# Two perceiver layers: context cross-attention, self-attention, masked feed-forward, gated experts

A Trainium2 kernel in raw Bass, and a series of changes to it. Each change is traced through the code, then its result is given.

Part one attends 32 batches of 64 tokens to 1601 keys. Each batch runs 26 score units, two per 128-key tile, while the keys, chunk maxima and shift of the next batch are prepared in the gaps. The tensor engine alternates s_bank for scores, accumulates values in v_bank and reuses w_bank for turned keys, queries, sums, spread, projection and shift rows. The scalar engine takes exponentials and copies, the vector engine does rope, maxima and normalising, Pool adds probabilities, and every hand-over is a counted semaphore. Fold prepares weights and normalised rows, and part two runs five sublayers over four token groups, two groups per trip, with x_new counting finished sublayers.

## The inputs

The reference program's inputs, by name, type and shape:

~~~text
x: float32 [32, 64, 256]
ctx_512: float32 [32, 1601, 64]
L0_xattn_Wq: float32 [2048, 256]
L0_xattn_w_kc_q: float32 [16, 128, 192]
L0_xattn_w_kc_kv: float32 [16, 128, 64]
L0_xattn_W_qr: float32 [16, 192, 64]
L0_xattn_W_kr: float32 [16, 64, 64]
L0_xattn_Wo: float32 [256, 2048]
L0_attn_w_qkv: float32 [768, 256]
L0_attn_b_qkv: float32 [768]
L0_attn_w_out: float32 [256, 256]
L0_attn_b_out: float32 [256]
L0_ffn_Wr: float32 [16, 256]
L0_ffn_br: float32 [16]
L0_ffn_W1: float32 [1024, 256]
L0_ffn_W2: float32 [256, 1024]
L1_xattn_Wq: float32 [256, 256]
L1_xattn_Wkv_expand: float32 [512, 64]
L1_xattn_Wout: float32 [256, 256]
L1_attn_Wq: float32 [256, 2048]
L1_attn_bq: float32 [2048]
L1_attn_Wk: float32 [256, 128]
L1_attn_bk: float32 [128]
L1_attn_Wv: float32 [256, 128]
L1_attn_bv: float32 [128]
L1_attn_Wo: float32 [2048, 256]
L1_attn_bo: float32 [256]
L1_ffn_Wr: float32 [256, 8]
L1_ffn_We: float32 [8, 256, 256]
L1_ffn_be: float32 [8, 256]
~~~

## The kernel

This version passes the check below. Parts that the changes do not touch are left out, as marked.

~~~python
from contextlib import ExitStack
import concourse.bass as bass
from concourse import mybir
ALU = mybir.AluOpType
ACT = mybir.ActivationFunctionType
AX = mybir.AxisListType
F32 = mybir.dt.float32
F16 = mybir.dt.float16
I32 = mybir.dt.int32
P = 128
B, S, D = 32, 64, 256
L, DC = 1601, 64
H = 16
TOK = B * S
NT = TOK // P
KT = -(-L // P)
KEYS = KT * P
FULL_P = L // KT
QC = H * S
HH = H // 2
UNITS = 2 * KT
CH = 416
NCH = KEYS // CH
QT = QC // P
MAXES = QT * NCH
MR = 3
RING = 7
GT = 4
NG = NT // GT
GTOK = GT * P
EPS = 1e-5
FIRST_U = (6, 7)
LAST_U = 20
TURN_U = (2, 3)
SUMS_U, SPREAD_U, OUT_U = 8, 12, 16
SHIFT_U = 22
SHIFT_BY_DVE = 1
HOLD_U = 0
SLOTS = [[(u, place) for u in range(FIRST_U[j], LAST_U + 1) for place in range(2) if place == 0 or u % 2 == 1] for j in range(2)]
def chunks_in(j, u, place):
    return [n for n in range(MAXES) if SLOTS[j][n * len(SLOTS[j]) // MAXES] == (u, place)]
class Steps:
    def __init__(self, engine, sem, base=0):
        self.engine, self.sem, self.base, self.n = engine, sem, base, 0
    def then(self, instruction, passed=None):
        instruction.then_inc(self.sem, 1)
        self.n += 1
        self.engine.wait_ge(self.sem, self.base + self.n)
        if passed:
            self.engine.sem_inc(passed, 1)
LN_STEPS = 14
def layernorm_rows(dve, steps, x_tiles, out_tiles, stats, mv, half_var, root, work, passed=None):
    n = len(x_tiles)
    for t in range(n - 1):
        dve.bn_stats(stats[:, t, :], x_tiles[t])
    steps.then(dve.bn_stats(stats[:, n - 1, :], x_tiles[n - 1]), passed)
    for t in range(n - 1):
        dve.bn_aggr(mv[:, t, :], stats[:, t, :])
    steps.then(dve.bn_aggr(mv[:, n - 1, :], stats[:, n - 1, :]))
    v = mv[:, 0:n, 1]
    dve.tensor_scalar(half_var[:, 0:n], v, EPS, -0.5, ALU.add, ALU.mult)
    steps.then(dve.tensor_scalar(work[:, 0:n], v, EPS, None, ALU.add))
    steps.then(dve.tensor_scalar(root[:, 0:n].bitcast(I32), work[:, 0:n].bitcast(I32), 1, None, ALU.logical_shift_right))
    steps.then(dve.tensor_scalar(root[:, 0:n].bitcast(I32), root[:, 0:n].bitcast(I32), -1.0, float(0x5F3759DF), ALU.mult, ALU.add))
    for _ in range(3):
        steps.then(dve.tensor_tensor(work[:, 0:n], root[:, 0:n], root[:, 0:n], ALU.mult))
        steps.then(dve.tensor_tensor(work[:, 0:n], work[:, 0:n], half_var[:, 0:n], ALU.mult))
        steps.then(dve.scalar_tensor_tensor(out=root[:, 0:n], in0=work[:, 0:n], scalar=1.5, in1=root[:, 0:n], op0=ALU.add, op1=ALU.mult))
    for t in range(n):
        last = dve.tensor_scalar(out_tiles[t], x_tiles[t], mv[:, t, 0:1], root[:, t:t + 1], ALU.subtract, ALU.mult)
    return last
def part_one(nc, a, x_res, ident, own, own_in):
    with ExitStack() as ctx:
        def sb(name, shape, dt=F32):
            return ctx.enter_context(nc.sbuf_tensor(name, shape, dt))
        def sem(name):
            return ctx.enter_context(nc.semaphore(name))
# ... lines 78 to 121 left out
        s_bank = [ctx.enter_context(nc.psum_tensor(f"s_bank{k}", [P, 512], F32)) for k in range(2)]
        m_bank = [ctx.enter_context(nc.psum_tensor(f"m_bank{k}", [P, 512], F32)) for k in range(MR)]
        v_bank = ctx.enter_context(nc.psum_tensor("v_bank", [P, 512], F32))
        w_bank = [ctx.enter_context(nc.psum_tensor(f"w_bank{k}", [P, 512], F32)) for k in range(2)]
# ... lines 126 to 134 left out
        key_low = sem("key_low")
        chunk_ready = sem("chunk_ready")
        chunk_max = sem("chunk_max")
        max_steps = sem("max_steps")
        shift_known = sem("shift_known")
        shift_ready = sem("shift_ready")
        shift_placed = [sem(f"shift_placed{c}") for c in range(2)]
        score_ready = sem("score_ready")
        exp_done = sem("exp_done")
        value_done = sem("value_done")
        held_done = sem("held_done")
        sum_added = sem("sum_added")
        sum_ready = sem("sum_ready")
# ... lines 148 to 154 left out
        block = ctx.enter_context(nc.Block())
        def walk(engine, first, step):
            first()
            step(0, True, False)
            with engine.Fori(1, NT - 1) as i:
                step(i, False, False)
            step(NT - 1, False, True)
        @block.sync
        def _(sp):
            def step(i, is_first, is_last):
                for j in range(2):
                    if not is_last:
                        sp.wait_ge(rope_done, 2 * i + j + 1)
                        load(sp, 2 * i + j + 2, j)
            load_own(sp, a, own, own_in)
            walk(sp, lambda: None, step)
            sp.wait_ge(own_in, 16 * len(OWN))
        @block.gpsimd
        def _(pool):
            def step(i, is_first, is_last):
                for j in range(2):
                    b = 2 * i + j
                    for k in range(1, KT):
                        pool.wait_ge(exp_done, UNITS * b + 2 * k + 2)
                        if k == 1:
                            if not is_first:
                                pool.wait_ge(sum_ready, b - 1)
                            before = probs[0]
                        else:
                            pool.wait_ge(sum_added, (KT - 1) * b + k - 1)
                            before = sums[j]
                        pool.tensor_tensor(sums[j][:, :, :], before[:, :, :], probs[k % RING][:, :, :], ALU.add).then_inc(sum_added, 1)
            walk(pool, lambda: None, step)
        def shift_copy(engine, b, j, c):
            engine.wait_ge(shift_ready, 2 * b + c + 1)
            dst, src = q_shift[j][DC:DC + 2, 8 * c:8 * c + 8, :].rearrange("p h s -> p (h s)"), w_bank[c][0:2, :]
            op = engine.activation(dst, src, ACT.Copy) if c < 2 - SHIFT_BY_DVE else engine.tensor_copy(dst, src)
            op.then_inc(shift_placed[c], 1)
        @block.scalar
        def _(act):
            def query_copy(tile):
                for piece in range(2):
                    act.wait_ge(query_ready, 2 * tile + piece + 1)
                    if not (isinstance(tile, int) and tile == 0):
                        act.wait_ge(stacked, 2 * tile)
                    act.activation(q_hi[:, 4 * piece:4 * piece + 4, :].rearrange("p a t -> p (a t)"), w_bank[piece][:, :], ACT.Copy).then_inc(query_high, 1)
            def key_copy(b, j, n):
                w = min(4 * P, KEYS - 512 * n)
                act.wait_ge(turned_ready, 4 * b + n + 1)
                act.activation(k_high[j][:, 512 * n:512 * n + w], w_bank[n % 2][:, 0:w], ACT.Copy).then_inc(key_high, 1)
            def double(b, j):
                act.wait_ge(rope_done, b + 1)
                act.activation(kv_pair[:, :, 1, :], kv_pair[:, :, 0, :], ACT.Copy).then_inc(doubled, 1)
            def fill_kv(b, j, first_use=False):
                if not first_use:
                    act.wait_ge(value_done, KT * (b - 1))
                act.activation(kv[j][:, :, :], kv_pair[:, :, 0, :], ACT.Copy).then_inc(kv_filled, 1)
            def hold(b, first_use=False):
                act.wait_ge(value_done, KT * (b + 1))
                if not first_use:
                    act.wait_ge(norm_done, b)
                act.activation(held[:, :], v_bank[:, :], ACT.Copy).then_inc(held_done, 1)
            def first():
                act.wait_ge(consts_in, 16 * 9)
                query_copy(0)
                double(0, 0)
                fill_kv(0, 0, first_use=True)
                for n in range(4):
                    key_copy(0, 0, n)
                for c in range(2 - SHIFT_BY_DVE):
                    shift_copy(act, 0, 0, c)
            def step(i, is_first, is_last):
                for j in range(2):
                    b = 2 * i + j
                    ahead = not (is_last and j == 1)
                    if ahead:
                        double(b + 1, 1 - j)
                    for u in range(UNITS):
                        k, half = divmod(u, 2)
                        act.wait_ge(score_ready, UNITS * b + u + 1)
                        if half == 0 and not (is_first and j == 0 and k < RING):
                            last = k - RING
                            batch = b
                            if last < 0:
                                last = max(t for t in range(k, KT, RING))
                                batch = b - 1
                            act.wait_ge(value_done, KT * batch + last + 1)
                            act.wait_ge(sum_added, (KT - 1) * batch + max(last, 1))
                        act.activation(probs[k % RING][:, half, :], s_bank[u % 2][:, :], ACT.Exp).then_inc(exp_done, 1)
                        if u == HOLD_U and not (is_first and j == 0):
                            hold(b - 1, first_use=is_first and j == 1)
                        if ahead:
                            if j == 1 and u == 1:
                                query_copy(i + 1)
                            if u == 1:
                                fill_kv(b + 1, 1 - j, first_use=is_first and j == 0)
                            if u == SHIFT_U:
                                for c in range(2 - SHIFT_BY_DVE):
                                    shift_copy(act, b + 1, 1 - j, c)
                            if 0 <= u - TURN_U[j] < 4:
                                key_copy(b + 1, 1 - j, u - TURN_U[j])
            walk(act, first, step)
            hold(B - 1)
        @block.vector
        def _(dve):
            def rope(b, j):
                dve.wait_ge(keys_in[j], 32 * ((b - j) // 2 + 1) if isinstance(b, int) else 16 * (b - j) + 32)
                if not (isinstance(b, int) and b == 0):
                    dve.wait_ge(turned_ready, 4 * b)
                    dve.wait_ge(kv_filled, b)
                dve.tensor_tensor(kv_pair[:, :, 0, :], raw[j][:, :, :], cos[:, :, :], ALU.mult).then_inc(rope_products, 1)
                dve.tensor_tensor(turned[:, :, 0:32], raw[j][:, :, 32:64], sin[:, :, 0:32], ALU.mult).then_inc(rope_products, 1)
                dve.tensor_tensor(turned[:, :, 32:64], raw[j][:, :, 0:32], sin[:, :, 32:64], ALU.mult).then_inc(rope_products, 1)
                dve.wait_ge(rope_products, 3 * b + 3)
                dve.tensor_tensor(kv_pair[:, :, 0, :], kv_pair[:, :, 0, :], turned[:, :, :], ALU.add).then_inc(rope_done, 1)
            def query_lows(tile):
                for piece in range(2):
                    dve.wait_ge(query_high, 2 * tile + piece + 1)
                    hi = q_hi[:, 4 * piece:4 * piece + 4, :].rearrange("p a t -> p (a t)")
                    lo = q_lo[:, 4 * piece:4 * piece + 4, :].rearrange("p a t -> p (a t)")
                    dve.tensor_tensor(lo, w_bank[piece][:, :], hi, ALU.subtract).then_inc(query_low, 1)
            def stack(b, j):
                if not (isinstance(b, int) and b < 2):
                    dve.wait_ge(score_ready, UNITS * (b - 1))
                dve.wait_ge(query_low, 2 * (b // 2) + 2 if isinstance(b, int) else b - j + 2)
                for e in range(2):
                    src = slice(DC * e, DC * e + DC)
# ... lines 282 to 300 left out
            def invert(b):
                dve.wait_ge(sum_ready, b + 1)
                dve.reciprocal(inv[0:QT, :], w_bank[0][0:QT, 0:P]).then_inc(inverted, 1)
            def normalise(b, j, tile):
                dve.wait_ge(spread_ready, b + 1)
                dve.wait_ge(held_done, b + 1)
                if j == 0 and not (isinstance(b, int) and b == 0):
                    dve.wait_ge(out_ready, tile)
                dve.tensor_tensor(mixed[:, :, j, :], held[:, :].rearrange("p (h s) -> p h s", h=HH),
                                  w_bank[1][:, :].rearrange("p (h s) -> p h s", h=HH), ALU.mult).then_inc(norm_done, 1)
            def add_out(tile):
                dve.wait_ge(out_ready, tile + 1)
                xt = x_res[:, bass.ds(tile, 1), :].rearrange("p a d -> p (a d)")
                dve.tensor_tensor(xt, w_bank[0][:, 0:D], xt, ALU.add).then_inc(x_added, 1)
            def first():
                dve.memset(inv[:, :], 0.0).then_inc(const_made, 1)
                dve.wait_ge(consts_in, 16 * 9)
                rope(0, 0)
                query_lows(0)
                stack(0, 0)
                key_lows(0, 0)
                for n in range(MAXES):
                    chunk(0, n)
                shift(0)
                for c in range(2 - SHIFT_BY_DVE, 2):
                    shift_copy(dve, 0, 0, c)
                rope(1, 1)
            def step(i, is_first, is_last):
                for j in range(2):
                    b = 2 * i + j
                    ahead = not (is_last and j == 1)
                    behind = not (is_first and j == 0)
# ... lines 333 to 343 left out
                        if behind and u == SPREAD_U:
                            normalise(b - 1, 1 - j, i)
                        if u == OUT_U and j == 0 and not is_first:
                            add_out(i - 1)
                    if ahead:
                        shift(b + 1)
                        for c in range(2 - SHIFT_BY_DVE, 2):
                            shift_copy(dve, b + 1, 1 - j, c)
                    if not is_last:
                        rope(b + 2, j)
            walk(dve, first, step)
            invert(B - 1)
            normalise(B - 1, 1, NT - 1)
            add_out(NT - 1)
        @block.tensor
        def _(pe):
            def queries(tile, after):
                for piece in range(2):
                    after(piece)
# ... lines 363 to 369 left out
            def turn_keys(b, j, n):
# ... lines 371 to 373 left out
                last.then_inc(turned_ready, 1)
            def chunk(b, j, n, first_batch=False):
                if n >= MR:
                    pe.wait_ge(chunk_max, MAXES * b + n - MR + 1)
# ... lines 378 to 394 left out
            def values(b, j, t):
                for half in range(2):
                    last = pe.matmul(v_bank[DC * half:DC * half + DC, :], kv[j][:, t, :], probs[t % RING][:, half, :],
                                     start=(t == 0), stop=(t == KT - 1))
                last.then_inc(value_done, 1)
# ... lines 400 to 431 left out
            def step(i, is_first, is_last):
                for j in range(2):
                    b = 2 * i + j
                    nb = b + 1
                    ahead = not (is_last and j == 1)
                    behind = not (is_first and j == 0)
                    for u in range(UNITS):
                        if u < 2:
                            pe.wait_ge(shift_placed[u], b + 1)
                        if not (is_first and j == 0 and u < 2):
                            pe.wait_ge(exp_done, UNITS * b + u - 1)
                        score(b, j, u)
                        if u == 0 and behind:
                            pe.wait_ge(exp_done, UNITS * b)
                            values(b - 1, 1 - j, KT - 1)
                        if ahead and j == 1 and u == 0:
                            queries(i + 1, lambda piece: pe.wait_ge(shift_placed[piece], b + 1))
                        if ahead and 0 <= u - TURN_U[j] < 4:
                            n = u - TURN_U[j]
                            if n == 0:
                                pe.wait_ge(doubled, nb + 1)
                            if n < 2:
                                if j == 1:
# ... lines 455 to 466 left out
                        if u % 2 == 1 and t >= 1:
                            pe.wait_ge(exp_done, UNITS * b + 2 * t)
                            if t == 1:
                                if behind:
                                    pe.wait_ge(held_done, b)
                                pe.wait_ge(kv_filled, b + 1)
                            values(b, j, t - 1)
# ... lines 474 to 482 left out
                            for n in chunks_in(j, u, 1):
                                if n < NCH:
                                    pe.wait_ge(key_high, 4 * nb + (CH * (n + 1) - 1) // 512 + 1)
                                chunk(nb, 1 - j, n)
                        if u == OUT_U and j == 0 and not is_first:
                            project(i - 1)
                        if ahead and u == SHIFT_U:
                            if j == 0 and not is_first:
                                pe.wait_ge(x_added, i)
                            elif behind:
                                pe.wait_ge(norm_done, b)
                            shift_rows(nb, 1 - j)
            walk(pe, first, step)
            pe.wait_ge(exp_done, UNITS * B)
            values(B - 1, 1, KT - 1)
            pe.wait_ge(norm_done, B - 1)
            add_keys(B - 1, 1)
            spread_inverse(B - 1)
            project(NT - 1)
def fold(nc, a, x_res, ident, to_query, to_out, y_cols, load_ahead):
    HG = 8
    with ExitStack() as ctx:
        def sb(name, shape, dt=F32):
            return ctx.enter_context(nc.sbuf_tensor(name, shape, dt))
        def sem(name):
            return ctx.enter_context(nc.semaphore(name))
        wq = sb("wq", [P, H, D])
        wkc = sb("wkc", [96, 2, H, P])
        wqr = sb("wqr", [DC, H, 192])
        wkr = sb("wkr", [DC, H, DC])
        wkv = sb("wkv", [P, H, DC])
        wo = sb("wo", [P, H, D])
        qr_kr = sb("qr_kr", [96, 2, H, DC])
        kc_kr = sb("kc_kr", [P, H, DC])
        y = sb("y", [P, NG, GT, D])
        stats = sb("stats", [P, GT, 6])
        mv = sb("mv", [P, GT, 2])
        half_var = sb("half_var", [P, GT])
        root = sb("root", [P, GT])
        work = sb("work", [P, GT])
        bank = [ctx.enter_context(nc.psum_tensor(f"fold_bank{k}", [P, 512], F32)) for k in range(8)]
# ... lines 524 to 540 left out
        FB = 4
        @block.sync
        def _(sp):
            def load_x(g):
                tiles = slice(GT * g, GT * g + GT)
                sp.dma_start(x_res[:, tiles, :], a["x"].rearrange("(t p) d -> p t d", p=P)[:, tiles, :]).then_inc(x_in[g], 16)
            sp.dma_start(wqr[:, :, :], a["wqr"]).then_inc(key_weights_in, 16)
            sp.dma_start(wkr[:, :, :], a["wkr"]).then_inc(key_weights_in, 16)
            sp.dma_start(ident[:, :], a["ident"]).then_inc(ident_in, 16)
            load_x(0)
            sp.dma_start(wkc[:, :, :, :], a["wkc"]).then_inc(wkc_in, 16)
            load_x(1)
            sp.dma_start(wq[:, :, :], a["wq"]).then_inc(wq_in, 16)
            load_x(2)
            load_x(3)
            sp.dma_start(wkv[:, :, :], a["wkv"]).then_inc(out_weights_in, 16)
            sp.dma_start(wo[:, :, :], a["wo"]).then_inc(out_weights_in, 16)
            load_ahead(sp)
        @block.tensor
        def _(pe):
            def turn_rows(g):
                pe.wait_ge(rows_ready, g + 1)
                for c in range(2):
                    if g >= 2:
                        pe.wait_ge(cols_copied, 2 * (g - 2) + c + 1)
                    out = bank[FB + (2 * g + c) % 4]
                    for t in range(GT):
                        last = pe.transpose(out[:, P * t:P * t + P], y[:, g, t, P * c:P * c + P], ident[:, :])
                    last.then_inc(cols_ready, 1)
            pe.wait_ge(key_weights_in, 32)
            n = 0
            def begin():
                if n >= FB:
                    pe.wait_ge(job_copied, n - FB + 1)
                return bank[n % FB]
            for c in range(2):
                for g in range(2):
                    out = begin()
                    for h in range(HG):
                        last = pe.matmul(out[0:96, DC * h:DC * h + DC], wqr[:, HG * g + h, 96 * c:96 * c + 96], wkr[:, HG * g + h, :], start=True, stop=True)
                    last.then_inc(job_ready, 1)
                    n += 1
            pe.wait_ge(wkc_in, 16)
            for g in range(2):
                out = begin()
                pe.wait_ge(job_copied, 4)
                for h in range(HG):
                    for c in range(2):
                        last = pe.matmul(out[:, DC * h:DC * h + DC], wkc[:, c, HG * g + h, :], qr_kr[:, c, HG * g + h, :], start=(c == 0), stop=(c == 1))
                last.then_inc(job_ready, 1)
                n += 1
            pe.wait_ge(ident_in, 16)
            turn_rows(0)
            pe.wait_ge(wq_in, 16)
            for c in range(2):
                for g in range(2):
                    out = begin()
                    pe.wait_ge(job_copied, 6)
                    for h in range(HG):
                        last = pe.matmul(out[:, DC * h:DC * h + DC], wq[:, HG * g + h, P * c:P * c + P], kc_kr[:, HG * g + h, :], start=True, stop=True)
                    last.then_inc(job_ready, 1)
                    n += 1
            turn_rows(1)
            turn_rows(2)
            turn_rows(3)
            pe.wait_ge(out_weights_in, 32)
            for g in range(HH // 2):
                out = begin()
                for h in range(2 * g, 2 * g + 2):
                    for half in range(2):
                        last = pe.matmul(out[DC * half:DC * half + DC, D * (h - 2 * g):D * (h - 2 * g) + D],
                                         wkv[:, HH * half + h, :], wo[:, HH * half + h, :], start=True, stop=True)
                last.then_inc(job_ready, 1)
                n += 1
        @block.scalar
        def _(act):
            def job(n):
                act.wait_ge(job_ready, n + 1)
                src = bank[n % FB][0:dests[n].shape[0], :]
                act.activation(dests[n], src.rearrange("p (h d) -> p h d", d=dests[n].shape[-1]), ACT.Copy).then_inc(job_copied, 1)
            def cols(g):
                for c in range(2):
                    act.wait_ge(cols_ready, 2 * g + c + 1)
                    act.activation(y_cols[:, c, GTOK * g:GTOK * g + GTOK], bank[FB + (2 * g + c) % 4][:, :], ACT.Copy).then_inc(cols_copied, 1)
            for n in range(6):
                job(n)
            cols(0)
            for n in range(6, 10):
                job(n)
            for g in range(1, NG):
                cols(g)
            for n in range(10, len(dests)):
                job(n)
        @block.vector
        def _(dve):
            for g in range(NG):
                dve.wait_ge(x_in[g], 16)
                steps = Steps(dve, ln_steps, LN_STEPS * g)
                last = layernorm_rows(dve, steps, [x_res[:, GT * g + t, :] for t in range(GT)], [y[:, g, t, :] for t in range(GT)],
                                      stats, mv, half_var, root, work)
                assert steps.n == LN_STEPS
                last.then_inc(rows_ready, 1)
PARTS = 5
NB0, TOP0 = 16, 4
NE, TOP1 = 8, 2
HF = 1024
HC = HF // P
HD = D // H
HPC = P // HD
PV = 2 * HD + 2
SM = GT * 2
RANK_STEPS = 5
ATT_STEPS = 4
GATE_STEPS = 6
FFN_BANKS = (2, 3, 4, 7)
XV_BANKS = (7, 2, 3, 4)
XR = 3
def rank_below(dve, steps, logits, n, tri, diff, order, rank, keep, top):
    shape = [P, GT, n, n]
    flat = [t.rearrange("p t i j -> p (t i j)") for t in (diff, order)]
# ... lines 661 to 666 left out
def part_two(nc, a, out_dram, x_res, ident, own):
    with ExitStack() as ctx:
        def sb(name, shape, dt=F32):
            return ctx.enter_context(nc.sbuf_tensor(name, shape, dt))
        def sem(name):
            return ctx.enter_context(nc.semaphore(name))
# ... lines 673 to 694 left out
        bank = [ctx.enter_context(nc.psum_tensor(f"bank{k}", [P, 512], F32)) for k in range(8)]
# ... lines 696 to 704 left out
        def wait_in(engine, name):
            engine.wait_ge(arrived[name], 16 * len(loads[name]))
# ... lines 707 to 816 left out
        SCALE = [float(D) ** -0.5, 1.0 / P]
        def x_tile(g, t):
            return x_res[:, bass.ds(g * GT + t, 1), :].rearrange("p a d -> p (a d)")
        def x_tiles(g, t, n):
            return x_res[:, bass.ds(g * GT + t, n), :].rearrange("p a d -> p (a d)")
        @block.sync
        def _(sp):
            def load(g):
                sp.dma_start(ctx_first[:, :, :, :], a["ctx_first"][:, bass.ds(g * 2 * GT, 2 * GT), :, :]).then_inc(first_in, 16)
            def step(i, ahead):
                for r in range(2):
                    if ahead or r == 0:
                        sp.wait_ge(xv_ready, 4 * (2 * i + r) + 4)
                        load(2 * i + r + 1)
                for r in range(2):
                    g = 2 * i + r
                    sp.wait_ge(x_new, 2 * PARTS * i + 2 * PARTS - 1 + r)
                    sp.dma_start(out_dram[bass.ds(g * GTOK, GTOK), :].rearrange("(t p) d -> p t d", p=P), x_res[:, bass.ds(g * GT, GT), :]).then_inc(stored, 16)
            sp.dma_start(pair_v[:, :, :, :], a["pair_v"]).then_inc(pair_v_const, 16)
            load(0)
            with sp.Fori(0, NG // 2 - 1) as i:
                step(i, True)
            step(NG // 2 - 1, False)
            sp.wait_ge(stored, 16 * NG)
        @block.gpsimd
        def _(pool):
            with pool.Fori(0, NG // 2) as i:
                def add_row(s, r):
                    pool.wait_ge(rows_ready, 2 * PARTS * i + 6 * s + r + 1)
                    pool.sem_inc(pool_passed, 1)
                    rows = x_res[:, bass.ds((2 * i + r) * GT, GT), :]
                    pool.tensor_tensor(rows, rows, att_row[s][:, :].unsqueeze(1).broadcast_to([P, GT, D]), ALU.add).then_inc(bias_added, 1)
                def cross_attention(g):
                    wait_in(pool, "cross_in")
                    pool.wait_ge(xk1_copied, g + 1)
                    pool.tensor_tensor(wide_k[1][:, :, :, :], xk1[:, :].rearrange("p (b s) -> p b s", s=S).unsqueeze(2).broadcast_to([P, 2 * GT, HPC, S]),
                                       head_mask[:, :].unsqueeze(1).unsqueeze(3).broadcast_to([P, 2 * GT, HPC, S]), ALU.mult).then_inc(wide1_done, 1)
                    for n in range(SM):
                        pool.wait_ge(xs_max, SM * g + n + 1)
                        pool.tensor_tensor(xs[n % XR][:, :, :], xs[n % XR][:, :, :], xmax[:, n % XR, :].unsqueeze(2).broadcast_to([P, HPC, S]), ALU.subtract).then_inc(xs_shifted, 1)
                for r in range(2):
                    add_row(0, r)
                for r in range(2):
                    cross_attention(2 * i + r)
                for r in range(2):
                    add_row(1, r)
        @block.scalar
        def _(act):
            with act.Fori(0, NG // 2) as i:
                def cols(n):
                    for c in range(2):
                        act.wait_ge(cols_ready, 2 * n + c + 1)
                        act.activation(yt[:, c, :], bank[c][:, :], ACT.Copy).then_inc(cols_copied, 1)
                def attention(s, r):
# ... lines 871 to 879 left out
                    act.wait_ge(vals_ready, 2 * n + 1)
                    act.activation(vals[:, 0:2, :].rearrange("p t d -> p (t d)"), bank[6][:, :], ACT.Copy).then_inc(vals_copied, 1)
                    act.wait_ge(att_steps, ATT_STEPS * n + 3)
                    for t in range(GT):
                        last = act.activation(att_p[:, t, :], masked[:, t, :], ACT.Exp, bias=att_shift[:, t:t + 1], scale=SCALE[s], accum_out=att_sum[:, t:t + 1])
                    last.then_inc(att_exp, 1)
                    act.wait_ge(att_turned, n + 1)
                    act.activation(att_pt[:, :], bank[1][:, :], ACT.Copy).then_inc(att_turned_copied, 1)
                def feed_forward(r):
                    g = 2 * i + r
                    cols(2 * PARTS * i + 2 + r)
                    for c in range(HC):
                        act.wait_ge(hidden_ready, HC * g + c + 1)
                        act.activation(hidden[:, c, :], bank[3 + c % 2][:, :], ACT.Gelu).then_inc(gelu_done, 1)
                        if c == HC - 2:
                            act.wait_ge(keep_turned, g + 1)
                            act.activation(keep_t[:, :], bank[7][0:NB0, :], ACT.Copy).then_inc(keep_copied, 1)
                def cross_attention(r):
                    g = 2 * i + r
                    if r == 0:
                        wait_in(act, "cross_in")
                    act.wait_ge(xk_ready, 2 * g + 2)
                    act.activation(xk1[:, :], bank[6][:, :], ACT.Copy).then_inc(xk1_copied, 1)
                    for h in range(HPC):
                        last = act.activation(wide_k[0][:, :, h, :], bank[5][:, :].rearrange("p (b s) -> p b s", s=S), ACT.Copy, scale=head_mask[:, h:h + 1])
                    last.then_inc(wide0_done, 1)
                    cols(2 * PARTS * i + 4 + r)
                    for c in range(2):
                        act.wait_ge(xq_ready, 2 * g + c + 1)
                        act.activation(xq[:, c, :], bank[c][:, :], ACT.Copy).then_inc(xq_copied, 1)
                    for n in range(SM + 2):
                        if n >= 2:
                            act.wait_ge(xpt_ready, SM * g + n - 1)
                            act.activation(xpt[n % 2][:, :, :].rearrange("p a q -> p (a q)"), bank[4 + n % 2][:, :], ACT.Copy).then_inc(xpt_copied, 1)
                        if n < SM:
                            act.wait_ge(xs_shifted, SM * g + n + 1)
                            act.activation(xp[n % 2][:, :], xs[n % XR][:, :, :].rearrange("p h s -> p (h s)"), ACT.Exp, scale=float(HD) ** -0.5).then_inc(xp_done, 1)
                    act.wait_ge(xot_ready, 2 * g + 1)
                    act.activation(xot[:, 0, :], bank[0][:, :], ACT.Copy).then_inc(xot_by_act, 1)
                def mix_experts(r):
                    g = 2 * i + r
# ... lines 921 to 923 left out
                    act.wait_ge(gate_turned, g + 1)
                    act.activation(gate_t[:, :], bank[7][0:NE, :], ACT.Copy).then_inc(gate_copied, 1)
                for r in range(2):
                    attention(0, r)
# ... lines 928 to 936 left out
        def _(dve):
            square = "p (t i j) -> p t i j"
            with dve.Fori(0, NG // 2) as i:
# ... lines 940 to 976 left out
                def feed_forward(r):
# ... lines 978 to 988 left out
                    for c in range(HC):
                        dve.wait_ge(spread_ready, HC * g + c + 1)
                        dve.wait_ge(gelu_done, HC * g + c + 1)
                        dve.tensor_tensor(hidden[:, c, :], bank[5 + c % 2][:, :], hidden[:, c, :], ALU.mult).then_inc(hidden_masked, 1)
                    dve.wait_ge(ffn_ready, g + 1)
                    for t, k in enumerate(FFN_BANKS):
                        last = dve.tensor_tensor(x_tile(g, t), bank[k][:, 0:D], x_tile(g, t), ALU.add)
                    last.then_inc(x_new, 1)
                def cross_attention(r):
                    g = 2 * i + r
                    normalise_other(2, r)
                    if r == 0:
                        wait_in(dve, "cross_in")
                    for k in range(4):
                        dve.wait_ge(xv_ready, 4 * g + k + 1)
                        for b2 in range(2):
                            last = dve.tensor_tensor(pair_v[:, 2 * k + b2, :, 0:2 * HD], bank[XV_BANKS[k]][:, D * b2:D * b2 + D].rearrange("p (a d) -> p a d", a=HPC),
                                                     pair_mask[:, :].rearrange("p (a d) -> p a d", a=HPC), ALU.mult)
                        last.then_inc(pair_v_done, 1)
                    def finish(t):
# ... lines 1009 to 1016 left out
                    for n in range(SM):
# ... lines 1018 to 1020 left out
                        dve.tensor_tensor(xs[n % XR][:, :, :], bank[2 + n % 2][:, :].rearrange("p (h s) -> p h s", s=S),
                                          causal[:, :].unsqueeze(1).broadcast_to([P, HPC, S]), ALU.add).then_inc(xs_masked, 1)
                        dve.wait_ge(xs_masked, SM * g + n + 1)
                        dve.tensor_reduce(xmax[:, n % XR, :], xs[n % XR][:, :, :], AX.X, ALU.max).then_inc(xs_max, 1)
# ... lines 1025 to 1034 left out
                def mix_experts(r):
# ... lines 1036 to 1043 left out
                    steps.then(dve.tensor_reduce(top[:, :], lg, AX.X, ALU.max))
                    dve.tensor_tensor(gate[:, :, :], lg, top[:, :].unsqueeze(2).broadcast_to([P, GT, NE]), ALU.subtract).then_inc(gate_shifted, 1)
                    n2 = GT * NE * NE
                    rank_below(dve, Steps(dve, rank_steps, RANK_STEPS * (4 * i + 2 + r)), lg, NE, tri1[:, :],
# ... lines 1048 to 1054 left out
                    for t in range(GT):
                        for e in range(NE):
                            m = NE * t + e
                            if e % 2 == 0:
                                dve.wait_ge(expert_ready, GT * NE // 2 * g + m // 2 + 1)
                            if e > 0:
                                dve.wait_ge(expert_added, GT * NE * g + m)
                            dve.scalar_tensor_tensor(out=x_tile(g, t), in0=bank[3 + e // 2][:, D * (e % 2):D * (e % 2) + D], scalar=gate[:, t, e:e + 1],
                                                     in1=x_tile(g, t), op0=ALU.mult, op1=ALU.add).then_inc(expert_added, 1)
                        if t == 0:
                            dve.wait_ge(expert_added, GT * NE * g + NE)
                            dve.wait_ge(gate_bias_ready, g + 1)
                            for k in range(2):
                                last = dve.tensor_tensor(x_tiles(g, 2 * k, 2), bank[k][:, :], x_tiles(g, 2 * k, 2), ALU.add)
                            last.then_inc(gate_bias_added, 1)
                            dve.wait_ge(gate_bias_added, g + 1)
                    dve.wait_ge(expert_added, GT * NE * (g + 1))
                    dve.sem_inc(x_new, 1)
                normalised(0, 0)
                for r in range(2):
                    attention(0, r)
                for r in range(2):
                    feed_forward(r)
                for r in range(2):
# ... lines 1079 to 1084 left out
        def _(pe):
            with pe.Fori(0, NG // 2) as i:
                def tile(t):
                    return slice(P * t, P * t + P)
                def cols(part, r):
                    n = 2 * PARTS * i + 2 * part + r
                    pe.wait_ge(rows_ready, n + 1)
                    for c in range(2):
                        for t in range(GT):
                            last = pe.transpose(bank[c][:, tile(t)], y[r][:, t, P * c:P * c + P], ident[:, :])
                        last.then_inc(cols_ready, 1)
                    pe.wait_ge(cols_copied, 2 * n + 2)
                    if part + r > 0:
                        pe.wait_ge(x_new, n)
                def attention(s, r):
                    n = 4 * i + 2 * s + r
                    cols(3 * s, r)
                    lins = 4 - 2 * s
                    if r == 0:
                        wait_in(pe, f"att{s}_in")
                    for c in range(lins):
                        for k in range(2):
                            last = pe.matmul(bank[2 + c][:, :], att_w[s][:, k, c, :], yt[:, k, :], start=(k == 0), stop=(k == 1))
                        last.then_inc(lin_ready, 1)
                    def values(tiles):
                        for t in tiles:
                            for k in range(2):
                                last = pe.matmul(bank[6 + t // 2][:, D * (t % 2):D * (t % 2) + D], yt[:, k, tile(t)], att_vo[s][:, k, :], start=(k == 0), stop=(k == 1))
                        last.then_inc(vals_ready, 1)
                    values((0, 1))
                    pe.wait_ge(lin_copied, 12 * i + (8 + 2 * r if s else 4 * r) + lins)
                    parts = lins // 2
                    for t in range(GT):
# ... lines 1118 to 1269 left out
OWN = {"wv0": [P, 2, D],
# ... lines 1271 to 1277 left out
def fold_values(nc, bank, own, att_vo, att_row, load_weights):
    with ExitStack() as ctx:
        def sb(name, shape, dt=F32):
            return ctx.enter_context(nc.sbuf_tensor(name, shape, dt))
        def sem(name):
            return ctx.enter_context(nc.semaphore(name))
# ... lines 1284 to 1291 left out
        def _(sp):
            load_weights(sp)
        @block.tensor
        def _(pe):
            for c in range(2):
                for k in range(2):
                    last = pe.matmul(bank[0][:, D * c:D * c + D], wv0[:, k, P * c:P * c + P], wo0[:, k, :], start=(k == 0), stop=(k == 1))
            last.then_inc(joined, 1)
            for k in range(2):
                last = pe.matmul(bank[1][:, 0:D], bv0[:, k, :], wo0[:, k, :], start=(k == 0), stop=(k == 1))
            last.then_inc(joined, 1)
            pe.wait_ge(heads_summed, 1)
            for c in range(2):
                last = pe.matmul(bank[2][:, D * c:D * c + D], wv1[:, P * c:P * c + P], wo1_sum[:, :], start=True, stop=True)
            last.then_inc(joined, 1)
            pe.matmul(bank[3][:, 0:D], bv1[:, :], wo1_sum[:, :], start=True, stop=True).then_inc(joined, 1)
        @block.scalar
        def _(act):
            for s in range(2):
                act.wait_ge(joined, 2 * s + 1)
                act.activation(att_vo[s][:, :, :].rearrange("p k d -> p (k d)"), bank[2 * s][:, :], ACT.Copy).then_inc(joined_copied, 1)
        @block.vector
        def _(dve):
            dve.tensor_reduce(wo1_sum[:, :], wo1[:, :, :].rearrange("p h d -> p d h"), AX.X, ALU.add).then_inc(heads_summed, 1)
            for s, bo in enumerate((bo0, bo1)):
                dve.wait_ge(joined, 2 * s + 2)
                dve.tensor_tensor(att_row[s][:, :], bank[2 * s + 1][:, 0:D], bo[:, :], ALU.add).then_inc(rows_made, 1)
def bass_perceiver_two_layers(nc, a, out):
    with ExitStack() as ctx:
        x_res = ctx.enter_context(nc.sbuf_tensor("x_res", [P, NT, D], F32))
        ident = ctx.enter_context(nc.sbuf_tensor("ident", [P, P], F32))
        own = {name: ctx.enter_context(nc.sbuf_tensor(name, shape, F32)) for name, shape in OWN.items()}
        own_in = ctx.enter_context(nc.semaphore("own_in"))
# ... lines 1325 to 1388 left out
def kernel(**inputs):
# ... lines 1390 to 1395 left out
    for name, v in _layouts({k: _np.asarray(v) for k, v in inputs.items()}).items():
        arrays[f"in_{name}"] = v
        args[name] = nc.dram_tensor(f"in_{name}", v.shape, _mybir.dt.from_np(v.dtype), kind="ExternalInput").ap()
    out = nc.dram_tensor("out", (TOK, D), _mybir.dt.float32, kind="ExternalOutput").ap()
# ... lines 1400 to 1403 left out
~~~

## The check

Each version is built for the chip and then run in the instruction-level simulator with its race detector on. The run must end, and the outputs must be finite and agree with the reference within bounds. A version can fail by a data race (a PSUM bank conflict among them), a semaphore race, a deadlock, NaN or inf, wrong values, a read of memory that it has not written, or a refusal by the build. The simulator fills memory that was never written with NaN and refuses most reads of bytes that still belong to an earlier tile.

## Change 1, to the kernel above

~~~diff
--- before.py
+++ after.py
@@ -30,10 +30,10 @@
 GTOK = GT * P
 EPS = 1e-5
 FIRST_U = (6, 7)
-LAST_U = 20
+LAST_U = 22
 TURN_U = (2, 3)
-SUMS_U, SPREAD_U, OUT_U = 8, 12, 16
-SHIFT_U = 22
+SUMS_U, SPREAD_U, OUT_U = 8, 11, 15
+SHIFT_U = 23
 SHIFT_BY_DVE = 1
 HOLD_U = 0
 SLOTS = [[(u, place) for u in range(FIRST_U[j], LAST_U + 1) for place in range(2) if place == 0 or u % 2 == 1] for j in range(2)]
@@ -253,8 +253,11 @@
                                     shift_copy(act, b + 1, 1 - j, c)
                             if 0 <= u - TURN_U[j] < 4:
                                 key_copy(b + 1, 1 - j, u - TURN_U[j])
+                    act.wait_ge(value_done, KT * (b + 1))
+                    if not (is_first and j == 0):
+                        act.wait_ge(norm_done, b)
+                    act.activation(held[:, :], v_bank[:, :], ACT.Copy).then_inc(held_done, 1)
             walk(act, first, step)
-            hold(B - 1)
         @block.vector
         def _(dve):
             def rope(b, j):
~~~

The change moves LAST_U, SPREAD_U, OUT_U and SHIFT_U, and has the scalar engine copy v_bank into held at the end of each batch, dropping hold(B - 1) but keeping the call at HOLD_U. Two things are to be checked: whether each held_done count awaited by normalise and values marks the last copy of that batch, and whether the end-of-batch wait on value_done can be met.

Batch 0 ends with `act.wait_ge(value_done, KT * (b + 1))`, a count of 13, and a copy into held that lifts held_done to 1. The kept `hold(b - 1, first_use=is_first and j == 1)` copies again at u = 0 of batch 1 and lifts it to 2. In batch 1 `values` awaits 1, and normalise(0) awaits 1, so both counts mark the first of two copies.

The thirteenth value_done comes from `values(b - 1, 1 - j, KT - 1)`, issued at u = 0 of batch 1 after exp_done 26. The scalar engine has issued 26 exponentials and its shift copy by then, so the wait is met and both copies run.

Both write all of held. Between them the scalar engine awaits rope_done 3, score_ready 27, value_done 8 and 13, and sum_added 7. Each comes from work that never waited on held_done, and `first_use` skips norm_done. Nothing shows the first write finished, so the two writes of held race. Both carry batch 0's sums, so this pair would leave the same bytes on a chip; the missing order breaks the check.

Verdict: it fails with a data race.

Result: the version failed with a data race.

~~~text
RaceCondition: Single-core race (core 0)
WRITE(held) without proper synchronization with prior op WRITE(held) which is Activation instruction #65, but this WRITE is only synchronized with Activation instructions through #64.
Prior Instruction I-956 : ACT Activation wait:S[value_done]>=13 out=[dt.float32@held_set:[[512, 128], [1, 512]]] in=[dt.float32@v_bank_set:[[512, 128], [1, 512]], 0, 1, 0] func=ActivationFunctionType.Copy  update:S[held_done]++1
Current Instruction I-964 : ACT Activation wait:S[value_done]>=13 out=[dt.float32@held_set:[[512, 128], [1, 512]]] in=[dt.float32@v_bank_set:[[512, 128], [1, 512]], 0, 1, 0] func=ActivationFunctionType.Copy  update:S[held_done]++1
~~~

## Change 2, to the kernel above

~~~diff
--- before.py
+++ after.py
@@ -30,10 +30,10 @@
 GTOK = GT * P
 EPS = 1e-5
 FIRST_U = (6, 7)
-LAST_U = 20
+LAST_U = 22
 TURN_U = (2, 3)
-SUMS_U, SPREAD_U, OUT_U = 8, 12, 16
-SHIFT_U = 22
+SUMS_U, SPREAD_U, OUT_U = 8, 11, 15
+SHIFT_U = 23
 SHIFT_BY_DVE = 1
 HOLD_U = 0
 SLOTS = [[(u, place) for u in range(FIRST_U[j], LAST_U + 1) for place in range(2) if place == 0 or u % 2 == 1] for j in range(2)]
~~~

The change alters only schedule constants: LAST_U becomes 22, SPREAD_U 11, OUT_U 15 and SHIFT_U 23. Two things are to be checked: whether every use of w_bank by the sums, spread, project and shift_rows still follows the last read of its earlier contents, and whether all MAXES chunks are issued and reduced before shift_rows without a cycle of waits among the engines.

On PE the users of w_bank follow each other as turn_keys (units 2 to 6), SUMS_U 8, SPREAD_U 11, OUT_U 15, SHIFT_U 23. Their guards are counts, not units. invert reads the sums in w_bank[0], normalise reads the spread in w_bank[1] and raises norm_done, and add_out reads the projection and raises x_added. Before shift_rows PE awaits x_added i, left by add_out(i - 1), or norm_done b, left by normalise(b - 1). queries then awaits `shift_placed[piece]`. In batch 0 neither wait is made. The change keeps this order of users and edits no guard, so every overwrite stays behind the last read, as in the passing kernel.

SLOTS[0] has 17 + 8 = 25 entries and SLOTS[1] has 24, so n * len // 32 gives each of the 32 chunks one slot, and chunk 31 lands on (22, 0), ahead of unit 23. A slot holds at most two chunks, while the chunk_max wait lets PE run three ahead. The vector engine therefore reaches shift without PE work of unit 23 or later, and held_done comes from unit 0 of the scalar engine. At unit 23 PE needs exponentials through 21 only. The scalar engine issues exponential 23 before its shift copy waits on PE, so no circle closes.

Verdict: it passes the check.

Result: the version passed the check.

## Change 3, on top of change 2

~~~diff
--- before.py
+++ after.py
@@ -241,8 +241,6 @@
                             act.wait_ge(value_done, KT * batch + last + 1)
                             act.wait_ge(sum_added, (KT - 1) * batch + max(last, 1))
                         act.activation(probs[k % RING][:, half, :], s_bank[u % 2][:, :], ACT.Exp).then_inc(exp_done, 1)
-                        if u == HOLD_U and not (is_first and j == 0):
-                            hold(b - 1, first_use=is_first and j == 1)
                         if ahead:
                             if j == 1 and u == 1:
                                 query_copy(i + 1)
~~~

The change removes the scalar engine's hold(b - 1) call at HOLD_U, so that the only remaining call is hold(B - 1) after the walk. Two things are to be checked: whether held_done reaches every count that normalise and the tensor engine wait for, and whether each batch's v_bank is copied into held before values starts the next batch there.

held_done is raised by hold alone, and its sole remaining call, `hold(B - 1)`, stands behind `walk(act, first, step)`. The count can become 1 only after all 32 batches and can never pass 1. normalise(b) awaits b + 1, and PE awaits b in every batch with `behind` true. In batch 1, at u = 3 where t is 1, PE meets `pe.wait_ge(held_done, b)` with a count of 0 against 1.

v_bank still holds batch 0's sums, uncopied. The same wait stands before `values(b, j, t - 1)`, so they are not overwritten; PE simply stops there, having issued the score of unit 3 but not that of unit 4.

The scalar engine finishes exponential 3 and then awaits score_ready 26 + 4 + 1 = 31, while PE has supplied 30. The key copy of unit 4 lies behind that wait, so key_high stops at 9, and hold(B - 1) lies much further behind. PE waits for held_done from the scalar engine, and the scalar engine waits for a score from PE. The circle is closed and the kernel deadlocks.

Verdict: it deadlocks.

Result: the version deadlocked.

~~~text
DeadlockException: Deadlock detected!
simulate(): machine quiescent with 17 timeline(s) still parked — deadlock:
  core 0 I-1908: parked on SemWait { wait: SyncWait { sync_type: semaphore, id: 127, ant_name: Some("key_high"), wait_mode: sem_ge_imm, wait_value: Some(10), wait_reg: None }, receive_overhead_ns: 7 }
  core 0 I-1910: parked on DeviceAcquire { device: Engine { engine: DVE, component: WAIT_STAGE }, role: OTHER, parts: DeviceParts { mask: 65535, mode: 0 } }
  core 0 I-1912: parked on DeviceAcquire { device: Engine { engine: DVE, component: WAIT_STAGE }, role: OTHER, parts: DeviceParts { mask: 65535, mode: 0 } }
  core 0 I-1914: parked on DeviceAcquire { device: Engine { engine: DVE, component: WAIT_STAGE }, role: OTHER, parts: DeviceParts { mask: 65535, mode: 0 } }
[cut]
~~~
